# Attention row-maximum pass: key blocks walked from the diagonal back to block 0, with the vector engine's accumulator waits rewritten to match

A Trainium2 kernel in raw Bass, reviewed for correctness before it was run.

## The reference

~~~python
import numpy as np
import jax
import jax.numpy as jnp
def _softmax(x, axis=-1):
    return jax.nn.softmax(x, axis=axis)
def _gelu(x):
    return jax.nn.gelu(x, approximate=True)
def _silu(x):
    return jax.nn.silu(x)
def _sigmoid(x):
    return jax.nn.sigmoid(x)
def _layernorm(x, axis=-1, eps=1e-05):
    m = jnp.mean(x, axis=axis, keepdims=True)
    v = jnp.var(x, axis=axis, keepdims=True)
    return (x - m) / jnp.sqrt(v + eps)
def _scatter_add(tgt, idx, src, axis=0):
    return tgt.at[idx].add(src)
def _segment_sum(src, seg, n):
    return jax.ops.segment_sum(src, seg, n)
kernel_name = 'mk_adaln_d1_jaxref_r4_f0587b'
def setup_inputs(seed: int=0):
    np.random.seed(seed)
    _w = jnp.asarray
    def _L0_attn_setup():
        import jax, jax.numpy as jnp
        import numpy as np
        B, S, E, H, P = (2, 512, 256, 16, 512)
        HD = E // H
        key = jax.random.key(seed)
        ks = jax.random.split(key, 10)
        std = E ** (-0.5)
        x = jax.random.normal(ks[0], (B, S, E), jnp.float32)
        Wq = jax.random.normal(ks[1], (E, E), jnp.float32) * std
        Wk = jax.random.normal(ks[2], (E, E), jnp.float32) * std
        Wv = jax.random.normal(ks[3], (E, E), jnp.float32) * std
        Wo = jax.random.normal(ks[4], (E, E), jnp.float32) * std
        rel_key = jax.random.normal(ks[5], (P, HD), jnp.float32) * 0.02
        z = jnp.zeros((E,), jnp.float32)
        return {'x': x, 'Wq': Wq, 'bq': z, 'Wk': Wk, 'bk': z, 'Wv': Wv, 'bv': z, 'Wo': Wo, 'bo': z, 'rel_key': rel_key}
    _L0_attn_in = _L0_attn_setup()
    def _L0_ffn_setup():
        import jax, jax.numpy as jnp
        import numpy as np
        B, S, D, O, E, K = (2, 512, 256, 256, 8, 2)
        key = jax.random.key(seed)
        ks = jax.random.split(key, 6)
        def w(k, shape, fan_in):
            return jax.random.normal(k, shape, jnp.float32) * fan_in ** (-0.5)
        return {'x': jax.random.normal(ks[0], (B, S, D), jnp.float32), 'gate_w': w(ks[1], (E, D), D), 'gate_b': jnp.zeros((E,), jnp.float32), 'w1': w(ks[2], (E, D, O), D), 'b1': jnp.zeros((E, O), jnp.float32), 'w2': w(ks[3], (E, O, O), O), 'b2': jnp.zeros((E, O), jnp.float32), 'w3': w(ks[4], (E, O, O), O), 'b3': jnp.zeros((E, O), jnp.float32)}
    _L0_ffn_in = _L0_ffn_setup()
    _L0_c = _w((lambda *s: np.random.randn(*s).astype(np.float32) * 0.05)(4, 256))
    _L0_wmod = _w((lambda *s: np.random.randn(*s).astype(np.float32) * 0.05)(256, 6 * 256) * 256 ** (-0.5))
    _d = {'L0_attn_x': _L0_attn_in['x'], 'L0_attn_Wq': _L0_attn_in['Wq'], 'L0_attn_bq': _L0_attn_in['bq'], 'L0_attn_Wk': _L0_attn_in['Wk'], 'L0_attn_bk': _L0_attn_in['bk'], 'L0_attn_Wv': _L0_attn_in['Wv'], 'L0_attn_bv': _L0_attn_in['bv'], 'L0_attn_Wo': _L0_attn_in['Wo'], 'L0_attn_bo': _L0_attn_in['bo'], 'L0_attn_rel_key': _L0_attn_in['rel_key'], 'L0_ffn_gate_w': _L0_ffn_in['gate_w'], 'L0_ffn_gate_b': _L0_ffn_in['gate_b'], 'L0_ffn_w1': _L0_ffn_in['w1'], 'L0_ffn_b1': _L0_ffn_in['b1'], 'L0_ffn_w2': _L0_ffn_in['w2'], 'L0_ffn_b2': _L0_ffn_in['b2'], 'L0_ffn_w3': _L0_ffn_in['w3'], 'L0_ffn_b3': _L0_ffn_in['b3'], 'L0_c': _L0_c, 'L0_wmod': _L0_wmod}
    _x0 = _d['L0_attn_x']
    _d['L0_attn_x'] = jax.random.normal(jax.random.fold_in(jax.random.key(seed), 1), (4, 2048, 256), dtype=_x0.dtype)
    del _x0
    return _d
def reference(L0_attn_x, L0_attn_Wq, L0_attn_bq, L0_attn_Wk, L0_attn_bk, L0_attn_Wv, L0_attn_bv, L0_attn_Wo, L0_attn_bo, L0_attn_rel_key, L0_ffn_gate_w, L0_ffn_gate_b, L0_ffn_w1, L0_ffn_b1, L0_ffn_w2, L0_ffn_b2, L0_ffn_w3, L0_ffn_b3, L0_c, L0_wmod):
    def _L0_attn_ref(x, Wq, bq, Wk, bk, Wv, bv, Wo, bo, rel_key):
        import jax, jax.numpy as jnp
        import numpy as np
        B, S, E, H, P = (2, 512, 256, 16, 512)
        HD = E // H
        b, s, e = x.shape
        p, hd = rel_key.shape
        h = e // hd
        scale = hd ** (-0.5)
        def split_heads(t):
            return t.reshape(b, s, h, hd).transpose(0, 2, 1, 3)
        q = split_heads(x @ Wq + bq)
        k = split_heads(x @ Wk + bk)
        v = split_heads(x @ Wv + bv)
        scores = jnp.einsum('bhid,bhjd->bhij', q, k)
        rel = jnp.einsum('bhid,pd->bhip', q, rel_key)
        i = jnp.arange(s)[:, None]
        j = jnp.arange(s)[None, :]
        rel_idx = jnp.clip(j - i + p - 1, 0, p - 1)
        bias = jnp.take_along_axis(rel, jnp.broadcast_to(rel_idx[None, None], (b, h, s, s)), axis=3)
        causal = j <= i
        logits = jnp.where(causal[None, None], (scores + bias) * scale, -jnp.inf)
        attn = jax.nn.softmax(logits, axis=-1)
        out = jnp.einsum('bhij,bhjd->bhid', attn, v)
        out = out.transpose(0, 2, 1, 3).reshape(b, s, e)
        return out @ Wo + bo
    def _L0_ffn_ref(x, gate_w, gate_b, w1, b1, w2, b2, w3, b3):
        import jax, jax.numpy as jnp
        import numpy as np
        B, S, D, O, E, K = (2, 512, 256, 256, 8, 2)
        probs = jax.nn.softmax(x @ gate_w.T + gate_b, axis=-1)
        _, topi = jax.lax.top_k(probs, K)
        onehot = jax.nn.one_hot(topi, E, dtype=probs.dtype)
        cw = jnp.einsum('bske,bsk->bse', onehot, probs[..., :K])
        out = jnp.zeros(x.shape[:2] + (O,), x.dtype)
        for e in range(E):
            h = jax.nn.relu(x @ w1[e] + b1[e])
            h = jax.nn.relu(h @ w2[e] + b2[e])
            h = h @ w3[e] + b3[e]
            out = out + cw[..., e:e + 1] * h
        return out
    x = L0_attn_x
    mod = (_silu(L0_c) @ L0_wmod).reshape(L0_c.shape[0], 6, 1, -1)
    sa, ca, ga, sb, cb, gb = (mod[:, 0], mod[:, 1], mod[:, 2], mod[:, 3], mod[:, 4], mod[:, 5])
    ga = (2 * (ga >= 0) - 1) * jnp.maximum(jnp.abs(ga), 0.25)
    gb = (2 * (gb >= 0) - 1) * jnp.maximum(jnp.abs(gb), 0.25)
    h = _layernorm(x, axis=-1) * (1 + ca) + sa
    x = x + ga * _L0_attn_ref(h, L0_attn_Wq, L0_attn_bq, L0_attn_Wk, L0_attn_bk, L0_attn_Wv, L0_attn_bv, L0_attn_Wo, L0_attn_bo, L0_attn_rel_key)
    h = _layernorm(x, axis=-1) * (1 + cb) + sb
    x = x + gb * _L0_ffn_ref(h, L0_ffn_gate_w, L0_ffn_gate_b, L0_ffn_w1, L0_ffn_b1, L0_ffn_w2, L0_ffn_b2, L0_ffn_w3, L0_ffn_b3)
    return x
_drawn_inputs = setup_inputs
def setup_inputs(seed=0):
    import zlib
    import numpy as np
    out = dict(_drawn_inputs(seed))
    spreads = {'L0_attn_bq': (0.0, 2.0),
     'L0_attn_bk': (0.0, 2.0),
     'L0_attn_bv': (0.0, 0.305),
     'L0_attn_bo': (0.0, 0.323),
     'L0_ffn_gate_b': (0.0, 0.611),
     'L0_ffn_b1': (0.0, 2.0),
     'L0_ffn_b2': (0.0, 2.0),
     'L0_ffn_b3': (0.0, 0.8)}
    factors = {'L0_attn_rel_key': 53.731, 'L0_ffn_w1': 2.689}
    for name, (base, spread) in spreads.items():
        noise = np.random.default_rng([zlib.crc32(name.encode()), seed]).standard_normal(out[name].shape)
        drawn = base * np.exp(spread * noise) if base else spread * noise
        out[name] = jnp.asarray(drawn.astype(out[name].dtype))
    for name, factor in factors.items():
        out[name] = (out[name] * factor).astype(out[name].dtype)
    return out
~~~

## The kernel before

This version passed the check below.

Parts that the change does not touch are left out, as marked.

~~~python
from contextlib import ExitStack
import concourse.bass as bass
from concourse import mybir
ALU = mybir.AluOpType
ACT = mybir.ActivationFunctionType
AX = mybir.AxisListType
F32 = mybir.dt.float32
F16 = mybir.dt.float16
U32 = mybir.dt.uint32
B, S, E = 4, 2048, 256
H, D, W = 16, 16, 512
P = 128
NB = S // P
EH = E // P
HH = 8
CH = 512
CPB = S // CH
NX = 8
EPS = 1e-5
SCALE = D ** -0.5
G = 4
NJ = W // P + 1
MASK = 30000.0
REL0 = P + W - 1
RELW = REL0 + P + G - 2
TABW = RELW - G + 1
class PhaseMemory:
# ... lines 28 to 35 left out
    def sb(self, name, shape, dt=F32):
        return self.ctx.enter_context(self.nc.sbuf_tensor(f"{self.tag}_{name}", shape, dt))
    def ps(self, name, shape):
        return self.ctx.enter_context(self.nc.psum_tensor(f"{self.tag}_{name}", shape, F32))
    def sem(self, name):
        self.taken.append(self.nc.alloc_semaphore(name=f"{self.tag}_{name}"))
# ... lines 42 to 44 left out
def phase_modulation(nc, io, keep):
    with PhaseMemory(nc, "mod") as a:
# ... lines 47 to 67 left out
        with nc.Block() as block:
# ... lines 69 to 115 left out
            def _(dve):
# ... lines 117 to 142 left out
                link(dve.scalar_tensor_tensor(out=flat(mag), in0=flat(raw), scalar=-1.0, in1=flat(raw),
                                              op0=ALU.mult, op1=ALU.max))
                link(dve.tensor_scalar(flat(raw), flat(mag), 0.25, None, ALU.max))
                link(dve.scalar_tensor_tensor(out=keep["gates"][:, :, :, :].rearrange("p k b e -> p (k b e)"),
                                              in0=sgn[:, :, :, :].rearrange("p k b e -> p (k b e)"), scalar=-1.0,
# ... lines 148 to 174 left out
def phase_project(nc, io, keep):
    with PhaseMemory(nc, "prj") as a:
        JT = CH // P
# ... lines 178 to 202 left out
        LN = 6
# ... lines 204 to 207 left out
        NK = B * CPB
        def order(eng, ahead, main):
            def batch(b, last):
                for c in range(CPB):
                    it = b * CPB + c
                    following = (b, c + 1, it + 1) if c + 1 < CPB else (b + 1, 0, it + 1)
                    main(b, c, it, None if last and c == CPB - 1 else following)
            ahead(0, 0, 0)
            with eng.Fori(0, B - 1) as b:
# ... lines 217 to 219 left out
        with nc.Block() as block:
# ... lines 221 to 233 left out
            def _(dve):
# ... lines 235 to 259 left out
                def main(b, c, it, following):
                    for n in range(4):
                        dve.wait_ge(qp_done[n], it + 1)
                        dve.wait_ge(lo_done[n], it)
                        bias = bq[:, n:n + 1] if n < 2 else bkr[:, n - 2:n - 1]
                        dve.tensor_scalar(qf[:, n, :], qp[n][:, :], bias, None, ALU.add).then_inc(qf_done[n], 1)
                        if n:
# ... lines 267 to 281 left out
                order(dve, ahead, main)
            @block.scalar
            def _(act):
                def root(b, c, it):
                    s, u = c % 2, slot_use(b, c)
                    act.wait_ge(var_done[s], u + 1)
                    act.activation(sd[:, s, :], ve[:, s, :], ACT.Sqrt).then_inc(sd_done[s], 1)
                def modulate(b, c, it):
                    s, u = c % 2, slot_use(b, c)
                    if c == 0:
                        for k, name in enumerate(("shift_a", "scale_a")):
                            act.activation(mod_now[:, k, :].unsqueeze(2), keep[name][:, :, bass.ds(b, 1)], ACT.Copy).then_inc(mod_set, 1)
                        act.wait_ge(mod_set, b * 2 + 2)
                    act.wait_ge(tp_done[s], u + 1)
                    for eh in range(EH):
                        last = act.activation(hT[:, s, eh, :], tp[eh][:, :], ACT.Identity,
                                              bias=mod_now[:, 0, eh:eh + 1],
                                              scale=mod_now[:, 1, eh:eh + 1])
                    last.then_inc(hT_done[s], 1)
                def ahead(b, c, it):
                    root(b, c, it)
                    modulate(b, c, it)
                def split(it, n):
                    act.wait_ge(qf_done[n], it + 1)
                    act.wait_ge(hi_out[n], it * 16)
                    act.wait_ge(lo_done[n], it)
                    act.activation(hi[:, n, :], qf[:, n, :], ACT.Copy).then_inc(hi_done[n], 1)
                def main(b, c, it, following):
                    split(it, 0)
                    if following:
                        root(*following)
                    for n in range(1, 4):
                        split(it, n)
                    if following:
                        act.wait_ge(vp_done[1], it)
                        modulate(*following)
                order(act, ahead, main)
            @block.tensor
            def _(pe):
                pe.wait_ge(weights, 48)
                def ahead(b, c, it):
                    s, u = c % 2, slot_use(b, c)
                    pe.wait_ge(xn_done[s], u + 1)
                    pe.wait_ge(hT_done[1 - s], u + s)
                    for eh in range(EH):
                        for j in range(JT):
                            last = pe.transpose(tp[eh][:, j * P:(j + 1) * P], xn[:, s, j, eh * P:(eh + 1) * P],
                                                keep["ident"][:, :])
                    last.then_inc(tp_done[s], 1)
                def main(b, c, it, following):
                    s, u = c % 2, slot_use(b, c)
                    pe.wait_ge(hT_done[s], u + 1)
                    for n in range(4):
                        w = wq if n < 2 else wk
                        pe.wait_ge(qf_done[n], it)
                        for eh in range(EH):
                            last = pe.matmul(qp[n][:, :], w[:, eh, (n % 2) * P:(n % 2 + 1) * P], hT[:, s, eh, :],
                                             start=(eh == 0), stop=(eh == EH - 1))
                        last.then_inc(qp_done[n], 1)
                    if following:
                        ahead(*following)
                    for n in range(2):
                        pe.wait_ge(vx_done[n], it)
                        for j in range(2):
                            for eh in range(EH):
                                last = pe.matmul(vp[n][:, j, :], hT[:, s, eh, (2 * n + j) * P:(2 * n + j + 1) * P],
                                                 wv[:, eh, :], start=(eh == 0), stop=(eh == EH - 1))
                        last.then_inc(vp_done[n], 1)
                order(pe, ahead, main)
            @block.sync
            def _(sp):
                sp.wait_ge(cleared, 1)
                sp.dma_start(io["s_q"][:, :, 2 * D].rearrange("b u h t -> (b u) (h t)"), nought[:, :]).then_inc(nought_out, 16)
                with sp.Fori(0, NK) as it:
                    for n in range(4):
                        for part, (buf, done, out) in enumerate(((hi, hi_done, hi_out), (lo, lo_done, lo_out))):
                            rows = slice(part * D, (part + 1) * D)
                            sp.wait_ge(done[n], it + 1)
                            sp.dma_start(io["s_q" if n < 2 else "s_k"][bass.ds(it * JT, JT), n % 2, rows].rearrange("j d h t -> (d h) j t"),
                                         buf[:, n, :].rearrange("p (j t) -> p j t", t=P)).then_inc(out[n], 16)
                    for n in range(2):
                        sp.wait_ge(vx_done[n], it + 1)
                        sp.dma_start(io["s_v"][bass.ds((it * 2 + n) * 2, 2)].rearrange("i p h d -> p i (h d)"),
                                     vx[:, 2 * n:2 * n + 2, :, :].rearrange("p i h d -> p i (h d)")).then_inc(vx_out[n], 16)
                for n in range(4):
                    sp.wait_ge(hi_out[n], NK * 16)
                    sp.wait_ge(lo_out[n], NK * 16)
                for n in range(2):
                    sp.wait_ge(vx_out[n], NK * 16)
                sp.wait_ge(nought_out, 16)
def phase_attention(nc, io, keep):
    AHEAD, SLOTS, NBUF = 2, 4, 3
    KM = 3 * D
    XQ, NG = P // 4, P // G
    NP = NB * (NB + 1) // 2
    first_pair = lambda i: i * (i + 1) // 2
    near = lambda i, j: i - j < NJ
    home = lambda i: i % NB
    def max_steps(i):
        out = []
        for j in range(home(i) + 1):
            out += [("near", j, x) for x in range(4)] if near(home(i), j) else [("far", j, r) for r in range(2)]
        return out + [("turn", 0, r) for r in range(4)] + [("rows", 0, 0)]
    in_bank = lambda step: 2 if step[0] == "far" else 1
    max_tiles = lambda i: sum(map(in_bank, max_steps(i)))
    first_tile = lambda i: sum(max_tiles(n) for n in range(i))
    NT = first_tile(NB)
    assert NT % NBUF == 0 and NP % 4 == 0
    def batch_maxima(maximum, b, i, steps, start, stop):
        n = first_tile(i) + sum(map(in_bank, steps[:start]))
        for step in steps[start:stop]:
            maximum(b, i, *step, n)
            n += in_bank(step)
    def batch(b, last, score=None, weigh=None, maximum=None, step=None):
        skip = lambda *a: None
        score, weigh, maximum, step = (f or skip for f in (score, weigh, maximum, step))
        for i in range(NB):
            step(b, i, last)
            ahead = i + AHEAD
            steps = [] if last and ahead >= NB else max_steps(ahead)
            total, places, done = len(steps), 3 * (i + 1) + (i == NB - 1), 0
            for place in range(places):
                j, part = place // 3, place % 3
                k = first_pair(i) + j
                if j > i:
                    pass
                elif part < 2:
                    score(b, i, j, k, part)
                elif k:
                    weigh(b, i - (j == 0), (j or i) - 1, k - 1)
                upto = total * (place + 1) // places
                batch_maxima(maximum, b, ahead, steps, done, upto)
                done = upto
        weigh(b, NB - 1, NB - 1, NP - 1)
    def order(eng, begin=None, **parts):
        if begin:
            begin()
        if "maximum" in parts:
            for i in range(AHEAD):
                batch_maxima(parts["maximum"], 0, i, max_steps(i), 0, len(max_steps(i)))
        with eng.Fori(0, B - 1) as b:
            batch(b, False, **parts)
        batch(B - 1, True, **parts)
    with PhaseMemory(nc, "att") as a:
        kn = a.sb("kn", [P, NB, HH, P], F16)
        kx = a.sb("kx", [P, AHEAD, HH, P], F16)
        vn = a.sb("vn", [P, NB, H, 2 * D])
        qs = a.sb("qs", [P, SLOTS, 2, HH, P], F16)
        qe = a.sb("qe", [P, 2, H, P], F16)
        qz = a.sb("qz", [P, SLOTS, NG, H, G], F16)
        qx = a.sb("qx", [P, SLOTS, NG, H, G], F16)
        pt = a.sb("pt", [P, 2, H, P])
        acc = a.sb("acc", [P, 2, H, P])
        mx = a.sb("mx", [P, 2, H])
        tick = a.sb("tick", [P, 3])
        mrow = a.sb("mrow", [H, 2, P], F16)
        on = a.sb("on", [P, 2, 4, P])
        minus = a.sb("minus", [D, HH * P], F16)
        which = a.sb("which", [G, NG * H, G], F16)
        ps = [a.ps(f"ps{t}", [P, 2, CH]) for t in range(2)]
        po = a.ps("po", [P, 4, P])
        pm = [a.ps(f"pm{n}", [P, CH]) for n in range(NBUF)]
        made, built, cleared = a.sem("made"), a.sem("built"), a.sem("cleared")
        kv_in, kx_in, qs_in, qe_in = a.sems("kv_in", NB), a.sem("kx_in"), a.sems("qs_in", SLOTS), a.sems("qe_in", 2)
        spread, m_out, m_in = a.sem("spread"), a.sem("m_out"), a.sems("m_in", 2)
        s_full, p_done, pair_done = a.sems("s_full", 2), a.sems("p_done", 2), a.sems("pair_done", 2)
        mx_full, mx_done = a.sem("mx_full"), a.sem("mx_done")
        on_done, on_out = a.sem("on_done"), a.sems("on_out", 2)
        HALF = NP // 2
        pair_count = lambda b, k: b * HALF + k // 2 + 1 + HALF
        done_count = lambda b, n: b * NT + n + 1 + NBUF
        blk = lambda b, i: bass.ds(b * NB + i, 1)
        def slot_free(eng, b, i):
            back = i - SLOTS if i >= SLOTS else NB + i - SLOTS
            k = first_pair(back + 1) - 1
            eng.wait_ge(pair_done[k % 2], pair_count(b, k) - (0 if i >= SLOTS else HALF))
        with nc.Block() as block:
            @block.sync
            def _(sp):
                sp.wait_ge(made, 2)
                for u in range(2):
                    sp.dma_start(kn[64 * u + KM:64 * u + 64].rearrange("r j h t -> r j (h t)"),
                                 minus[:, :].unsqueeze(1).broadcast_to([D, NB, HH * P])).then_inc(built, 16)
                    sp.dma_start(kx[64 * u + KM:64 * u + 64].rearrange("r j h t -> r j (h t)"),
                                 minus[:, :].unsqueeze(1).broadcast_to([D, AHEAD, HH * P])).then_inc(built, 16)
                sp.dma_start(qx[G * D:G * D + G].rearrange("r s g h i -> r s (g h i)"),
                             which[:, :, :].rearrange("r n i -> r (n i)").unsqueeze(1).broadcast_to([G, SLOTS, P * H])).then_inc(built, 16)
                sp.wait_ge(cleared, 1)
                def load_k(dst, b, j, done):
                    for u in range(2):
                        for r, rows in ((0, 2 * D), (2 * D, D)):
                            sp.dma_start(dst[64 * u + r:64 * u + r + rows].rearrange("r h t -> r (h t)"),
                                         io["s_k"][blk(b, j), u, 0:rows].rearrange("o r h t -> (o r) (h t)")).then_inc(done, 16)
                def load_kv(b, j):
                    load_k(kn[:, j % NB], b, j, kv_in[j % NB])
                    sp.dma_start(vn[:, j % NB].rearrange("p h d -> p (h d)"),
                                 io["s_v"][blk(b, j)].rearrange("o p h d -> (o p) (h d)")).then_inc(kv_in[j % NB], 16)
                def load_qs(b, i):
                    s = i % SLOTS
                    for u in range(2):
                        for r, rows in ((D, 2 * D + 1), (0, D)):
                            sp.dma_start(qs[64 * u + r:64 * u + r + rows, s, u].rearrange("r h t -> r (h t)"),
                                         io["s_q"][blk(b, i), u, 0:rows].rearrange("o r h t -> (o r) (h t)")).then_inc(qs_in[s], 16)
                def load_qe(b, i):
                    for part in range(2):
                        for u in range(2):
                            sp.dma_start(qe[64 * part:64 * part + 64, i % 2, u * HH:(u + 1) * HH].rearrange("p h t -> p (h t)"),
                                         io["s_q"][blk(b, i), u, part * D:(part + 1) * D].rearrange("o r h t -> (o r) (h t)")
                                         .partition_broadcast(G)).then_inc(qe_in[i % 2], 16)
                def begin():
                    load_qe(0, 0)
                    load_qs(0, 0)
                    load_kv(0, 0)
                    load_qe(0, 1)
                    load_qs(0, 1)
                    load_kv(0, 1)
                    load_qs(0, 2)
                    for j in range(2, NB):
                        load_kv(0, j)
                    for i in range(2, SLOTS):
                        sp.wait_ge(spread, i - 1)
                        load_qe(0, i)
                def step(b, i, last):
                    if not last or i + SLOTS - 1 < NB:
                        slot_free(sp, b, i + SLOTS - 1)
                        sp.wait_ge(cleared, 1)
                        load_qs(b, i + SLOTS - 1)
                    if not last or i + SLOTS < NB:
                        sp.wait_ge(spread, b * NB + i + SLOTS - 1)
                        sp.wait_ge(cleared, 1)
                        load_qe(b, i + SLOTS)
                    if i == NB // 2 and not last:
                        for j in range(AHEAD):
                            load_k(kx[:, j], b, NB + j, kx_in)
                    if i == NB - 1 and not last:
                        for j in range(NB):
                            k = first_pair(i) + j
                            sp.wait_ge(pair_done[k % 2], pair_count(b, k))
                            sp.wait_ge(cleared, 1)
                            load_kv(b, NB + j)
                order(sp, begin, step=step)
            @block.gpsimd
            def _(pool):
                pool.memset(minus[:, :], -1.0)
                pool.memset(which[:, :, :], MASK).then_inc(made, 1)
                pool.wait_ge(made, 1)
                pool.affine_select(out=which[:, :, :], in_=which[:, :, :], compare_op=ALU.is_equal,
                                   fill=0.0, base=0, pattern=[[0, NG * H], [-1, G]], channel_multiplier=1).then_inc(made, 1)
                def expand(b, i):
                    s = i % SLOTS
                    pool.wait_ge(qe_in[i % 2], b * (NB // 2 * 64) + i // 2 * 64 + 64)
                    for rows, dst in ((P, qz), (G * D, qx)):
                        for u in range(2):
                            heads = slice(u * HH, (u + 1) * HH)
                            last = pool.tensor_tensor(dst[0:rows, s, :, heads, :],
                                                      qe[0:rows, i % 2, heads].rearrange("p h (g i) -> p g h i", i=G),
                                                      keep["mask_i"][0:rows, :].unsqueeze(1).unsqueeze(1).broadcast_to([rows, NG, HH, G]),
                                                      ALU.mult)
                    last.then_inc(spread, 1)
                def begin():
                    for i in range(SLOTS - 1):
                        expand(0, i)
                def maximum(b, i, kind, j, r, n):
                    if kind != "rows":
                        return
                    s, u = i % SLOTS, i % 2
                    pool.wait_ge(mx_done, done_count(b, n))
                    pool.dma_start(io["s_m"][blk(b, i)].rearrange("o h t -> (o h) t"), mrow[:, u, :]).then_inc(m_out, 16)
                    pool.wait_ge(m_out, b * (NB * 16) + (i + 1) * 16)
                    for e in (1, 0):
                        pool.dma_start(qs[64 * e + KM:64 * e + KM + 1, s, e],
                                       io["s_m"][blk(b, i), e * HH:(e + 1) * HH]).then_inc(m_in[u], 16)
                def store(b, i):
                    pool.wait_ge(on_done, b * NB + i + 1)
                    pool.dma_start(io["s_o"][blk(b, i)].rearrange("o c r t -> r (o c) t"), on[:, i % 2]).then_inc(on_out[i % 2], 16)
                def step(b, i, last):
                    if i:
                        store(b, i - 1)
                    if not last or i + SLOTS - 1 < NB:
                        slot_free(pool, b, i + SLOTS - 1)
                        expand(b, i + SLOTS - 1)
                def weigh(b, i, j, k):
                    if i == j == NB - 1:
                        store(b, i)
                order(pool, begin, maximum=maximum, step=step, weigh=weigh)
                for u in range(2):
                    pool.wait_ge(on_out[u], B * NB // 2 * 16)
            @block.vector
            def _(dve):
                dve.memset(qs[:, :, :, :, :], 0.0).then_inc(cleared, 1)
                dve.memset(tick[:, 0:1], 0.0).then_inc(pair_done[0], HALF)
                dve.memset(tick[:, 1:2], 0.0).then_inc(pair_done[1], HALF)
                dve.memset(tick[:, 2:3], 0.0).then_inc(mx_done, NBUF)
                def maximum(b, i, kind, j, r, n):
                    u = i % 2
                    if kind == "near":
                        dve.wait_ge(mx_full, b * NT + n + 1)
                        held = acc[:, u, :, r * XQ:(r + 1) * XQ]
                        got = pm[n % NBUF][:, :].rearrange("p (h c) -> p h c", c=XQ)
                        if j == 0:
                            dve.tensor_copy(held, got).then_inc(mx_done, 1)
                        else:
                            dve.wait_ge(mx_done, done_count(b, n - 4 if near(home(i), j - 1) else n - 1 - r))
                            dve.tensor_tensor(held, got, held, ALU.max).then_inc(mx_done, 1)
                    if kind == "far":
                        for e in range(2):
                            dve.wait_ge(mx_full, b * NT + n + e + 1)
                            held = acc[:, u, e * HH + 4 * r:e * HH + 4 * r + 4, :]
                            got = pm[(n + e) % NBUF][:, :].rearrange("p (h c) -> p h c", c=P)
                            if j == 0:
                                dve.tensor_copy(held, got).then_inc(mx_done, 1)
                            else:
                                dve.wait_ge(mx_done, done_count(b, n + e - 4))
                                dve.tensor_tensor(held, got, held, ALU.max).then_inc(mx_done, 1)
                    if kind == "turn":
                        dve.wait_ge(mx_full, b * NT + n + 1)
                        dve.reduce_max(mx[:, u, 4 * r:4 * r + 4], pm[n % NBUF][:, :].rearrange("p (h k) -> p h k", k=P),
                                       AX.X).then_inc(mx_done, 1)
                    if kind == "rows":
                        dve.wait_ge(mx_full, b * NT + n + 1)
                        dve.wait_ge(m_in[u], b * (NB // 2 * 32) + i // 2 * 32)
                        dve.tensor_copy(mrow[:, u, :], pm[n % NBUF][0:H, 0:P]).then_inc(mx_done, 1)
                def weigh(b, i, j, k):
                    if j < i:
                        return
                    dve.wait_ge(pair_done[k % 2], pair_count(b, k))
                    dve.wait_ge(on_out[i % 2], b * (NB // 2 * 16) + i // 2 * 16)
                    dve.tensor_copy(on[:, i % 2], po[:, :, :]).then_inc(on_done, 1)
                order(dve, maximum=maximum, weigh=weigh)
            @block.scalar
            def _(act):
                def score(b, i, j, k, t):
                    act.wait_ge(s_full[t], b * NP + k + 1)
                    act.wait_ge(pair_done[k % 2], pair_count(b, k) - 1)
                    if near(i, j):
                        act.activation(pt[:, k % 2, :, t * 64:t * 64 + 64].rearrange("p h (x c) -> p x h c", x=2),
                                       ps[t][:, :, :].rearrange("p x (h c) -> p x h c", c=XQ), ACT.Exp, scale=SCALE).then_inc(p_done[t], 1)
                    else:
                        act.activation(pt[:, k % 2].rearrange("p (e h) c -> p e h c", e=2)[:, :, 4 * t:4 * t + 4, :],
                                       ps[t][:, :, :].rearrange("p e (h c) -> p e h c", c=P), ACT.Exp, scale=SCALE).then_inc(p_done[t], 1)
                order(act, score=score)
            @block.tensor
            def _(pe):
                pe.wait_ge(built, 80)
                def near_scores(bank, keys, i, j, x, exact):
                    s, rows = i % SLOTS, 64 + KM + 1
                    pairs, groups = bank.rearrange("p (e h c) -> p e h c", e=2, h=HH), bank.rearrange("p (h g i) -> p h g i", h=H, i=G)
                    for h in range(HH):
                        pe.matmul(pairs[:, :, h], keys[0:rows, h, :], qs[0:rows, s, :, h, x * XQ:(x + 1) * XQ],
                                  start=(h == 0), stop=False, skip_group_check=True)
                    for g in range(XQ // G):
                        y = REL0 + 1 - G - (home(i) - j) * P - (x * XQ + G * g)
                        last = pe.matmul(groups[:, :, g], keep["table_x"][:, y:y + P], qx[0:G * D + G, s, x * (XQ // G) + g],
                                         start=False, stop=(g == XQ // G - 1 and not exact), skip_group_check=True)
                        if exact:
                            last = pe.matmul(groups[:, :, g], keep["table_z"][:, y:y + P], qz[:, s, x * (XQ // G) + g],
                                             start=False, stop=(g == XQ // G - 1), skip_group_check=True)
                    return last
                def far_scores(bank, i, j, e, h, c):
                    s, rows = i % SLOTS, slice(64 * e, 64 * e + KM + 1)
                    return pe.matmul(bank[:, c * P:(c + 1) * P], kn[rows, j, h, :], qs[rows, s, e, h, :],
                                     start=True, stop=True, skip_group_check=True)
                def maximum(b, i, kind, j, r, n):
                    if kind in ("near", "far") and j == r == 0:
                        pe.wait_ge(qs_in[i % SLOTS], b * (NB // SLOTS * 64) + i // SLOTS * 64 + 64)
                        pe.wait_ge(spread, b * NB + i + 1)
                    if kind == "near":
                        keys = kn[:, j] if i < NB else kx[:, j]
                        if r == 0 and (j == home(i) or i == AHEAD):
                            if i < NB:
                                pe.wait_ge(kv_in[j], b * 80 + 80)
                            else:
                                pe.wait_ge(kx_in, b * (AHEAD * 64) + AHEAD * 64)
                        pe.wait_ge(mx_done, done_count(b, n - NBUF))
                        near_scores(pm[n % NBUF][:, :], keys, i, j, r, False).then_inc(mx_full, 1)
                    if kind == "far":
                        pe.wait_ge(mx_done, done_count(b, n + 1 - NBUF))
                        pe.wait_ge(built, 80)
                        for c in range(4):
                            for e in range(2):
                                last = far_scores(pm[(n + e) % NBUF][:, :], i, j, e, 4 * r + c, c)
                                if c == 3:
                                    last.then_inc(mx_full, 1)
                    if kind == "turn":
                        pe.wait_ge(mx_done, done_count(b, max(n - NBUF, n - 1 - r)))
                        for h in range(4):
                            last = pe.transpose(pm[n % NBUF][:, h * P:(h + 1) * P], acc[:, i % 2, 4 * r + h, :], keep["ident"][:, :])
                        last.then_inc(mx_full, 1)
                    if kind == "rows":
                        pe.wait_ge(mx_done, done_count(b, n - 1))
                        pe.transpose(pm[n % NBUF][0:H, 0:P], mx[:, i % 2, :], keep["ident"][:, :]).then_inc(mx_full, 1)
                def score(b, i, j, k, t):
                    if j == t == 0:
                        pe.wait_ge(m_in[i % 2], b * (NB // 2 * 32) + i // 2 * 32 + 32)
                    if t == 0 and i < AHEAD and j == i:
                        pe.wait_ge(kv_in[j], b * 80 + 80)
                    pe.wait_ge(p_done[t], b * NP + k)
                    if near(i, j):
                        for x in range(2):
                            last = near_scores(ps[t][:, x], kn[:, j], i, j, 2 * t + x, True)
                        last.then_inc(s_full[t], 1)
                    else:
                        pe.wait_ge(built, 80)
                        for c in range(4):
                            for e in range(2):
                                last = far_scores(ps[t][:, e], i, j, e, 4 * t + c, c)
                        last.then_inc(s_full[t], 1)
                def weigh(b, i, j, k):
                    if j == 0:
                        pe.wait_ge(on_done, b * NB + i)
                    for t in range(2):
                        pe.wait_ge(p_done[t], b * NP + k + 1)
                    for h in range(H):
                        last = pe.matmul(po[32 * (h % 4):32 * (h % 4) + 32, h // 4, :], vn[:, j, h, :], pt[:, k % 2, h, :],
# ... lines 696 to 698 left out
def phase_ffn(nc, io, keep):
    JT = CH // P
    NK = B * CPB
    with PhaseMemory(nc, "ffn") as a:
# ... lines 703 to 755 left out
        NW = 9 * 16
        LN, RS = 6, 11
        NS = CPB * NX
        LAG = 2
        def order(eng, piece, step, weights, piece_first=True):
            for n in range(NX):
                piece(0, 0, 0, n)
                for e in (2 * n - NX, 2 * n - NX + 1) if n >= NX // 2 else ():
                    weights(e)
            def batch(b, last):
                for k in range(NS + LAG):
                    prepare = k < NS and not (last and k >= NS - NX)
                    nb, nc_ = (b, k // NX + 1) if k // NX + 1 < CPB else (b + 1, 0)
                    if prepare and piece_first:
                        piece(nb, nc_, b * CPB + k // NX + 1, k % NX)
# ... lines 771 to 776 left out
        with nc.Block() as block:
# ... lines 778 to 810 left out
            def _(pool):
# ... lines 812 to 827 left out
                def step(b, k):
                    if k < NS:
                        pool.wait_ge(p2_full[EH - 1], b * NS + max(k - 1, 0))
                        for eh in range(EH):
                            pool.wait_ge(h1_done[eh], b * NS + k + 1)
# ... lines 833 to 854 left out
            def _(dve):
# ... lines 856 to 901 left out
                def route(b, c, it):
# ... lines 903 to 917 left out
                    for j in range(JT):
                        last = dve.max(out=top[:, j, :], in_=pr[:, j, :])
                    link(last)
                    dve.memset(tick[:, :], 0.0)
# ... lines 922 to 933 left out
                def piece(b, c, it, n):
                    for j in ((0, 1), (2,), (3,))[n] if n < 3 else ():
                        normalise_heads(b, c, it, j)
                    if n == 3:
# ... lines 938 to 948 left out
                def step(b, k):
                    if 1 <= k <= NS:
                        dve.wait_ge(p3_full[1], b * NS + max(k - LAG, 0))
                        n = k - 1
                        for eh in range(EH):
# ... lines 954 to 963 left out
                    for m in range(2):
# ... lines 965 to 967 left out
                        for j in (2 * m, 2 * m + 1):
                            w = cw[:, s, j, e:e + 1]
                            if e == 0:
                                last = dve.tensor_scalar(y[:, s, j, :], p3[m][:, j % 2, :], w, None, ALU.mult)
                            else:
                                last = dve.scalar_tensor_tensor(out=y[:, s, j, :], in0=p3[m][:, j % 2, :], scalar=w,
                                                                in1=y[:, s, j, :], op0=ALU.mult, op1=ALU.add)
# ... lines 975 to 977 left out
            def _(act):
# ... lines 979 to 1010 left out
                def step(b, k):
                    if k < NS:
                        act.wait_ge(p2_full[EH - 1], b * NS + max(k - 1, 0))
                        relu(h1_s, h1_f, p1, b1, p1_full, h1_split, h1_done, b, k)
                    if 1 <= k <= NS:
                        act.wait_ge(p3_full[1], b * NS + max(k - LAG, 0))
                        relu(h2_s, h2_f, p2, b2, p2_full, h2_split, h2_done, b, k - 1)
                order(act, piece, step, hi_weights)
            @block.tensor
            def _(pe):
                pe.wait_ge(weights, NW)
                PARTS = ((0, 0), (0, 1), (1, 0))
# ... lines 1023 to 1030 left out
                def step(b, k):
                    if k < NS:
                        if k % NX == 0:
                            pe.wait_ge(hT_split, b * CPB + k // NX + 1)
                        pe.wait_ge(w_split, k + 1 if k < NX else NX)
                        layer(b, k, 0, hT_s[:, k // NX % 2], p1, p1_full, h1_done)
                    if 1 <= k <= NS:
# ... lines 1038 to 1089 left out
SCRATCH = {
# ... lines 1091 to 1097 left out
KEEP = {
# ... lines 1099 to 1103 left out
def adaln_moe_layer(nc, **io):
    for name, (shape, dt) in SCRATCH.items():
        io[name] = nc.dram_tensor(name, shape, dt).ap()
    with ExitStack() as ctx:
        keep = {name: ctx.enter_context(nc.sbuf_tensor(name, shape, dt)) for name, (shape, dt) in KEEP.items()}
# ... lines 1109 to 1112 left out
def kernel(**inputs):
# ... lines 1114 to 1134 left out
    for name, v in laid.items():
        v = _np.ascontiguousarray(v)
        arrays[f"in_{name}"] = v
        io[name] = nc.dram_tensor(f"in_{name}", v.shape, _mybir.dt.from_np(v.dtype), kind="ExternalInput").ap()
    io["out"] = nc.dram_tensor("out_0", (B, S, E), _mybir.dt.from_np(_np.dtype("float32")), kind="ExternalOutput").ap()
# ... lines 1140 to 1143 left out
~~~

## The change

The row-maximum pass now visits key blocks from the diagonal down, so the near tiles come first and the far tiles after them. Every query block then starts its accumulator `acc` with a `tensor_copy` from the diagonal tile, and the far branch no longer needs a copy case. The vector engine's waits on its own `mx_done` are recomputed for the new sequence: four tiles back in general, and the last near tile where far tiles begin.

~~~diff
--- before.py
+++ after.py
@@ -378,9 +378,9 @@
     near = lambda i, j: i - j < NJ
     home = lambda i: i % NB
     def max_steps(i):
         out = []
-        for j in range(home(i) + 1):
+        for j in reversed(range(home(i) + 1)):
             out += [("near", j, x) for x in range(4)] if near(home(i), j) else [("far", j, r) for r in range(2)]
         return out + [("turn", 0, r) for r in range(4)] + [("rows", 0, 0)]
     in_bank = lambda step: 2 if step[0] == "far" else 1
     max_tiles = lambda i: sum(map(in_bank, max_steps(i)))
@@ -577,23 +577,20 @@
                     if kind == "near":
                         dve.wait_ge(mx_full, b * NT + n + 1)
                         held = acc[:, u, :, r * XQ:(r + 1) * XQ]
                         got = pm[n % NBUF][:, :].rearrange("p (h c) -> p h c", c=XQ)
-                        if j == 0:
+                        if j == home(i):
                             dve.tensor_copy(held, got).then_inc(mx_done, 1)
                         else:
-                            dve.wait_ge(mx_done, done_count(b, n - 4 if near(home(i), j - 1) else n - 1 - r))
+                            dve.wait_ge(mx_done, done_count(b, n - 4))
                             dve.tensor_tensor(held, got, held, ALU.max).then_inc(mx_done, 1)
                     if kind == "far":
                         for e in range(2):
                             dve.wait_ge(mx_full, b * NT + n + e + 1)
                             held = acc[:, u, e * HH + 4 * r:e * HH + 4 * r + 4, :]
                             got = pm[(n + e) % NBUF][:, :].rearrange("p (h c) -> p h c", c=P)
-                            if j == 0:
-                                dve.tensor_copy(held, got).then_inc(mx_done, 1)
-                            else:
-                                dve.wait_ge(mx_done, done_count(b, n + e - 4))
-                                dve.tensor_tensor(held, got, held, ALU.max).then_inc(mx_done, 1)
+                            dve.wait_ge(mx_done, done_count(b, n - 2 * r - 1 if near(home(i), j + 1) else n + e - 4))
+                            dve.tensor_tensor(held, got, held, ALU.max).then_inc(mx_done, 1)
                     if kind == "turn":
                         dve.wait_ge(mx_full, b * NT + n + 1)
                         dve.reduce_max(mx[:, u, 4 * r:4 * r + 4], pm[n % NBUF][:, :].rearrange("p (h k) -> p h k", k=P),
                                        AX.X).then_inc(mx_done, 1)
~~~

## The check

The check is the build for the chip, then a run in the instruction-level simulator with its race detector on. The run must end, and the outputs must be finite and agree with the reference within bounds. The ways it can end:

A. it passes
B. a data race: two accesses to the same memory (SBUF, PSUM or DRAM) that nothing orders, a PSUM bank conflict among them
C. a semaphore race: a wait that different increments can meet, or an increment or clear that is not ordered with a wait and can change what the wait sees
D. deadlock or hang: instructions wait on each other for ever, whether the build finds the cycle, the simulator stops, or the run times out
E. NaN or inf turns up in an output or on the way
F. wrong values: finite, but they differ from the reference by more than the check allows
G. a read of memory that was never written or still holds another tile's data, or an access out of bounds
H. the build refuses the kernel: no space, an operand or instruction that the hardware rules do not allow, or a check of the builder such as low-precision accumulation
I. the chip stops the program with an error

## The review, before the run

**Tile numbering.** `max_steps` still yields 4 tiles per near block, 4 per far block, 4 turns and one rows step. `first_tile`, `NT` and `NT % NBUF == 0` are therefore unchanged. All engines walk the same list, so bank `n % NBUF` agrees everywhere.

**`acc`, vector engine against itself.** A near tile (j, r) follows (j+1, r) by exactly four tiles, so `done_count(b, n - 4)` is right. Let F be the first far tile. Step r has n = F + 2r, and `n - 2 * r - 1` is F - 1, the last near tile. The far tile needs all four column quarters, and F - 1 covers them. Later far tiles repeat every four, so `n + e - 4` is right. Every row has a near diagonal tile, so dropping the far copy is safe.

**`acc` against the transposes.** A turn waits for at least tile `n - 1 - r`, the last score tile, whichever kind it is. Reuse by block i+2 is behind a later `mx_full`. Safe.

**`pm` banks.** Near tiles wait for `n - NBUF`, and far pairs wait for `n + 1 - NBUF`. Safe.

**`kn` and `kx`.** The guard `r == 0 and (j == home(i) or i == AHEAD)` does not depend on direction. Block 2 waits on `kv_in[2]`, `[1]`, `[0]` in turn, each before its use. Far tiles use keys that were waited for earlier. Safe.

**`qs` and `qx`, the tensor engine's inputs.** This place deserves the least trust. Their only gate in the maximum pass is `if kind in ("near", "far") and j == r == 0:`, followed by waits on `qs_in[i % SLOTS]` and `spread`. With ascending j this was the first step of each block. With descending j it is the first step of the last key block.

Take b = 0, i = 1. The steps are ("near", 1, 0..3), then ("near", 0, 0..3). The first has j = 1, so the gate is skipped. The tensor engine waits only for `kv_in[1] >= 80` and `mx_done >= done_count(0, 6)`, since n = 9.

It then runs `near_scores`. Its first matmuls read `qs[0:rows, s, :, h, ...]` in slot 1, which `load_qs(0, 1)` fills under `qs_in[1]`. Next it reads `qx[0:G * D + G, s, ...]`, which Pool's `expand(0, 1)` writes and signals as `spread` 2. So far the tensor engine has seen only `spread >= 1` and `qs_in[0] >= 64`, from block 0.

Nothing supplies the `spread` edge indirectly:
- `kv_in[1]` counts only the five key and value transfers. The Trainium skill's page "DMA: Bandwidth & Descriptors" says that completion is not FIFO per issuing engine.
- Even if queue order were granted, it says nothing about Pool's write of `qx`.
- `mx_done` comes from the vector engine, which waits on neither `qs_in` nor `spread`.

For i = 4 and above the slot is a reused one. `load_qs` and `expand` wait through `slot_free` for the old block's scores, but not for these early reads by the new block. The gate finally runs at j = 0, after up to fifteen blocks have been scored.

A stale maximum might leave the softmax nearly unchanged, because it is only a shift. That hides the error in the values, not the unordered accesses.

**Uninitialised reads.** `qs` is cleared, but `qx` rows 0 to 63 are not. An early read of `qx` could meet unwritten bytes. The `qs` matmuls come first, and slot 1's query load is issued early, so the unordered `qs` read should be reported first.

**Deadlock.** The moved waits wait for the same loads, only later. `slot_free` depends on earlier pairs only. No cycle found.

**Semaphores.** No increments changed. The next use of `qs_in[s]` still follows block i's scores, which follow the gate.

**Build.** Shapes, operands and dtypes are as before.

Chances: A 2%, B 91%, C 1%, D 1%, E 1%, F 1%, G 3%, H 0%, I 0%.

Forecast: B

## The result

The version failed with a data race.

~~~text
RaceCondition: Single-core race (core 0)
READ(att_qx) without proper synchronization with prior op WRITE(att_qx) which is Pool instruction #57, but this READ is only synchronized with Pool instructions through #54.
Prior Instruction I-2625 :  PL TensorTensor out=[dt.float16@att_qx_set+2048:[[8192, 64], [64, 32], [1, 32]]] in=[dt.float16@att_qe_set+2048:[[4096, 64], [4, 32], [128, 8], [1, 4]], dt.float16@mask_i_set:[[4, 64], [0, 32], [0, 8], [1, 4]]] op=AluOpType.mult 
Current Instruction I-10463 :  PE Matmult out=[dt.float32@att_pm0_set:[[512, 128], [32, 16], [1, 4]]] in=[dt.float16@att_qx_set+2048:[[8192, 68], [1, 64]], dt.float16@table_x_set+636:[[766, 68], [1, 128]]] start_tensor_calc=False stop_tensor_calc=False tile_size=(128, 128) tile_position=(0, 0) 
~~~

## The repair

A later version passed the same check. Against the failing version:

~~~diff
--- before.py
+++ after.py
@@ -633,19 +633,19 @@
                         if exact:
                             last = pe.matmul(groups[:, :, g], keep["table_z"][:, y:y + P], qz[:, s, x * (XQ // G) + g],
                                              start=False, stop=(g == XQ // G - 1), skip_group_check=True)
                     return last
                 def far_scores(bank, i, j, e, h, c):
                     s, rows = i % SLOTS, slice(64 * e, 64 * e + KM + 1)
                     return pe.matmul(bank[:, c * P:(c + 1) * P], kn[rows, j, h, :], qs[rows, s, e, h, :],
                                      start=True, stop=True, skip_group_check=True)
                 def maximum(b, i, kind, j, r, n):
-                    if kind in ("near", "far") and j == r == 0:
+                    if kind == "near" and j == home(i) and r == 0:
                         pe.wait_ge(qs_in[i % SLOTS], b * (NB // SLOTS * 64) + i // SLOTS * 64 + 64)
                         pe.wait_ge(spread, b * NB + i + 1)
                     if kind == "near":
                         keys = kn[:, j] if i < NB else kx[:, j]
                         if r == 0 and (j == home(i) or i == AHEAD):
                             if i < NB:
                                 pe.wait_ge(kv_in[j], b * 80 + 80)
                             else:
                                 pe.wait_ge(kx_in, b * (AHEAD * 64) + AHEAD * 64)
~~~

## Why

The change reverses the order of key blocks in `max_steps`: `for j in reversed(range(home(i) + 1)):`. The tensor engine's `maximum` still admits a new query block with `if kind in ("near", "far") and j == r == 0:`. Under that test stand the only waits of the maximum pass on `qs_in[i % SLOTS]` and `spread`. With ascending j it was true at a block's first step. With descending j it is true only when key block 0 comes up, after every other key block of that row. Blocks 0 and 16 have `home(i)` equal to 0 and are unaffected.

The message can be counted out.

- **Slot.** One slot of `qx` holds NG * H * G = 32 * 16 * 4 = 2048 elements. `att_qx_set+2048` is therefore slot 1, group 0.
- **Step.** `table_x_set+636` is y = 639 + 1 - 4 = 636. That means j == `home(i)`, x = 0, g = 0, the first read of `qx` in a diagonal tile.
- **Bank.** Block 0 uses tiles 0 to 8 (4 near, 4 turns, 1 rows). Block 1 starts at tile 9, and 9 % 3 = 0 gives `pm0`, as printed.
- **Pool.** `expand` issues four products: `qz` for u = 0 and 1, then `qx` for u = 0 and 1. The reported write covers 64 rows and, in each of the 32 groups, 32 elements (8 heads of 4), from the slot's start. It is the third product, `qx` with u = 0.

Before this read the tensor engine had passed only block 0's gate, `spread` >= 1. The last product of `expand(0, 0)` raises that, and it fits #54. Then #55 to #58 are `expand(0, 1)`, and its third product is #57. The bank and slot alone would also allow other blocks, 9 and 13 among them. The back-to-back expansions in Pool's `begin` make block 1 the natural reading.

No other wait supplies the edge. For tile 9 the tensor engine waits for `kv_in[1]` >= 80 and for `mx_done` >= done_count(0, 6) = 10. The first counts key and value loads. The second comes from the vector engine, which never waits on `spread`.

The one line of the repair that matters is `if kind == "near" and j == home(i) and r == 0:`. The diagonal tile is always near and is now the first step of every block, so both waits run before any read of `qs` or `qx`. For block 1 the wait is `spread` >= 2, which the last product of `expand(0, 1)` raises. This is a real cross-engine edge, not a way to silence the detector, and the repaired version passed the same check. The thresholds are unchanged. The repair shows no other hunk, so the reversed order and the rewritten `mx_done` waits on `acc` stayed and were not at fault.

The same condition also left `qs` unguarded, and the matmuls on `qs` stand before the one reported. The tool did not name them. The evidence does not settle whether the detector accepted an order through `kv_in[1]`, whose loads are issued after the slot's query load from the same engine, or saw that access in some other way. Races in the later, reused slots follow from the code but were not run to a report.

## On a chip

The missing edge is real on a chip: nothing but a semaphore orders the tensor engine against Pool, as the Trainium skill's page "Trainium Architecture — The Big Picture" says of all engines. If Pool were late, the row maximum would be built from unwritten or stale `qx`. Whether the timing would ever let that happen, and how much of a wrong maximum would survive the softmax, was not run.

## The review in hindsight

The forecast was right, and so was the cause. The deciding step was to ask, for each guard keyed on a loop index, whether the index still marks the first trip: "With descending j it is the first step of the last key block." Working out block 1 with tile n = 9, `spread >= 1` and `mx_done >= done_count(0, 6)` then closed off every indirect order for `qx`. That is the case that fits the report.

One prediction was wrong: "the unordered `qs` read should be reported first." The tool named `qx`. The review's ground was that the `qs` matmuls come first. It had reasoned that completion is not FIFO per issuing engine, and took it that the detector would report that access. Its own next bullet, "Even if queue order were granted, it says nothing about Pool's write of `qx`", held the stronger case. That one needs no assumption about DMA order, since `spread` is the only semaphore that `expand` raises, and the tensor engine had not yet waited for its second increment.

## What to carry to other kernels

When a loop's direction is changed, list every test in every engine that uses the index to mean "first" or "last", and check each against the new order. Here the vector engine's tests were rewritten while the tensor engine's admission test `j == r == 0` kept the old order. A wait placed after the first read of what it guards gives that read no order. Where the order after one engine's compute, such as Pool's write of `qx`, is meant to come through another engine's load or semaphore, check that this other engine had waited for the producer before it issued that load or raised that semaphore.
